# A change to a kernel

A Trainium2 kernel in raw Bass. Each change is traced through the code before it is run; then its result is given, and at the end why.

## The inputs

From the reference program:

~~~python
kernel_name = 'mk_flamingo_gated_d2_seqx_r4_53ba38'
~~~

The reference program's inputs, by name, type and shape:

~~~text
x: float32 [8, 256, 512]
ctx_2048: float32 [8, 256, 512]
mask_Bx1x2048_fk1: float32 [8, 1, 512]
g_xattn: float32 [2]
g_ffn: float32 [2]
L0_xattn_Wq: float32 [256, 256]
L0_xattn_bq: float32 [256]
L0_xattn_Wk: float32 [256, 256]
L0_xattn_bk: float32 [256]
L0_xattn_Wv: float32 [256, 256]
L0_xattn_bv: float32 [256]
L0_ffn_gate_w: float32 [64, 512]
L0_ffn_wg: float32 [64, 512, 192]
L0_ffn_wu: float32 [64, 512, 192]
L0_ffn_wd: float32 [64, 192, 512]
L1_xattn_Wi: float32 [1536, 16]
L1_xattn_bi: float32 [16]
L1_xattn_Wf: float32 [1536, 16]
L1_xattn_bf: float32 [16]
L1_xattn_ln_scale: float32 [512]
L1_ffn_rn_pre1: float32 [512]
L1_ffn_rn_pre2: float32 [512]
L1_ffn_rn_post1: float32 [512]
L1_ffn_rn_post2: float32 [512]
L1_ffn_rn_post: float32 [512]
L1_ffn_w_gate: float32 [512, 2048]
L1_ffn_w_up: float32 [512, 2048]
L1_ffn_w_down: float32 [2048, 512]
L1_ffn_router_w: float32 [512, 8]
L1_ffn_router_scale: float32 [512]
L1_ffn_per_expert_scale: float32 [8]
L1_ffn_we_gate: float32 [8, 512, 256]
L1_ffn_we_up: float32 [8, 512, 256]
L1_ffn_we_down: float32 [8, 256, 512]
~~~

## The kernel

This version passes the check below. Parts that the changes do not touch are left out, as marked.

~~~python
import numpy as np
import concourse.bass as bass
from concourse import mybir
from contextlib import ExitStack
F32 = mybir.dt.float32
BF16 = mybir.dt.bfloat16
I32 = mybir.dt.int32
U32 = mybir.dt.uint32
ALU = mybir.AluOpType
ACT = mybir.ActivationFunctionType
AX = mybir.AxisListType
P = 128
B, C, T = 8, 256, 512
CT = C // P
NT = B * CT
NTOK = B * C
HC = T // P
NH = 16
class Chain:
    def __init__(self, eng, sem, base=0):
        self.eng, self.sem, self.base, self.n = eng, sem, base, 0
    def __call__(self, ins):
        self.n += 1
        ins.then_inc(self.sem, 1)
        self.eng.wait_ge(self.sem, self.base + self.n)
class Room:
# ... lines 27 to 33 left out
    def sb(self, name, shape, dt=F32):
        return self.ctx.enter_context(self.nc.sbuf_tensor(f"{self.tag}_{name}", shape, dt))
    def ps(self, name, shape, dt=F32):
        return self.ctx.enter_context(self.nc.psum_tensor(f"{self.tag}_{name}", shape, dt))
    def sem(self, name):
        self.sems.append(self.nc.alloc_semaphore(f"{self.tag}_{name}"))
        return self.sems[-1]
# ... lines 41 to 65 left out
def constants(nc, K):
    with ExitStack() as ctx:
# ... lines 68 to 73 left out
        def _(pool):
            nc.gpsimd.memset(K["ident"][:], 0.0).then_inc(filled, 1)
            pool.wait_ge(filled, 1)
            nc.gpsimd.affine_select(out=K["ident"][:], in_=K["ident"][:], compare_op=ALU.not_equal, fill=1.0,
                                    base=0, pattern=[[-1, P]], channel_multiplier=1).then_inc(filled, 1)
            pool.wait_ge(filled, 2)
        @block.sync
        def _(sp):
            sp.dma_start(graw[:, 0:2], row_of(K["g_xattn"])).then_inc(gload, 16)
            sp.dma_start(graw[:, 2:4], row_of(K["g_ffn"])).then_inc(gload, 16)
# ... lines 84 to 87 left out
def row_stats(nc, X, tag, eps, rms, mean, rstd, second=None):
    with ExitStack() as ctx:
# ... lines 90 to 93 left out
        dv = r.sem("dv")
# ... lines 95 to 98 left out
        def _(dve):
            with dve.Fori(0, NT) as i:
                ins = nc.vector.bn_stats(st[:, i, :], X[:, i, :])
                ins.then_inc(dv, 1)
            dve.wait_ge(dv, NT)
# ... lines 104 to 123 left out
HD = 16
GH = 4
NG = NH // GH
NN = B * NG
QROWS = ("h", "h", "m", "h", "l", "m")
KROWS = ("h", "m", "h", "l", "h", "m")
NEG = 1000000.0
MROW = 6 * HD
MAXROW = MROW + 9
NROW = MAXROW + 3
VW = HD + 1
# ... lines 135 to 140 left out
def attention(nc, io, X, K, S):
    ident, gate = K["ident"], K["gate"]
    mask8 = io["mask"].rearrange("b a t -> (b a) t")
    with ExitStack() as outer:
# ... lines 145 to 147 left out
        V = o.sb("V", [P, NN, HC * GH * VW])
        row_stats(nc, X, "at_st", 1e-5, False, mean, rstd)
        with ExitStack() as ctx:
# ... lines 151 to 153 left out
            rest = r.sb("rest", [B, T])
            mp = r.sb("mp", [B, 3, T], BF16)
# ... lines 156 to 158 left out
            dv = r.sem("dv")
# ... lines 160 to 172 left out
            def _(sp):
# ... lines 174 to 176 left out
                part = {"h": 0, "m": 1, "l": 2}
                for rows, dst, src in ((QROWS, S["mq"], ap), (KROWS, S["mk"], mp)):
                    view = dst.rearrange("(b g) r t -> b g r t", g=NG)
                    for g in range(NG):
                        for k, w in enumerate(rows):
                            sp.dma_start(view[:, g, k, :], src[:, part[w], :]).then_inc(stored, 16)
# ... lines 183 to 194 left out
        with ExitStack() as ctx:
# ... lines 196 to 201 left out
            tmb = r.sb("tmb", [P, 2, T])
# ... lines 203 to 205 left out
            rest = r.sb("rest", [P, 2, T])
# ... lines 207 to 223 left out
            dv = r.sem("dv")
# ... lines 225 to 229 left out
            def _(sp):
# ... lines 231 to 241 left out
                with sp.Fori(0, B // 2) as i:
                    for u in range(2):
# ... lines 244 to 247 left out
                        sp.dma_start(tmb[:, u, :], mask8[bass.ds(b, 1)].broadcast_to([P, T])).then_inc(in_loaded[u], 16)
# ... lines 249 to 270 left out
            def _(pe):
                pe.wait_ge(wload, 16 * (3 + 4 + 1 + B * HC))
                n = 0
                for k in range(3):
                    for co in range(CT):
                        if n >= 2:
                            pe.wait_ge(evacuated, n - 1)
                        for ci in range(CT):
                            last = nc.tensor.transpose(pt[:, n % 2, ci * P:ci * P + P],
                                                       wraw[:, k, co, ci * P:ci * P + P], ident[:])
                        last.then_inc(transposed, 1)
                        n += 1
                pe.wait_ge(evacuated, n)
                with pe.Fori(0, B // 2) as i:
                    for u in range(2):
# ... lines 286 to 288 left out
                        for ct in range(CT):
                            for k, rhs in enumerate((xn, src)):
                                pe.wait_ge(proj_free, 4 * b + 2 * ct + k + 1)
                                for c in range(CT):
                                    last = nc.tensor.matmul(pq[:, k, :], wT[:, k, c, ct * P:ct * P + P],
                                                            rhs[:, u, c, :], start=(c == 0), stop=(c == CT - 1))
                                last.then_inc(projected, 1)
                        for s in range(HC):
                            pe.wait_ge(vfree, 4 * b + s + 1)
                            for c in range(CT):
                                last = nc.tensor.matmul(pv[:, s % 2, 0:C], src[:, u, c, s * P:s * P + P],
                                                        wT[:, 2, c, :], start=(c == 0), stop=(c == CT - 1))
                            last.then_inc(vproj, 1)
# ... lines 302 to 304 left out
            def _(dve):
# ... lines 306 to 316 left out
                with dve.Fori(0, B // 2) as i:
                    c = Chain(dve, dv, 1 + i * (2 * per))
                    for u in range(2):
                        b = 2 * i + u
                        for ct in range(CT):
                            tile = CT * b + ct
                            c(nc.vector.tensor_scalar(xn[:, u, ct, :], X[:, tile, :],
                                                      mean[:, bass.ds(tile, 1)], rstd[:, bass.ds(tile, 1)],
                                                      ALU.subtract, ALU.mult))
                        dve.sem_inc(normed, 1)
                        dve.wait_ge(in_loaded[u], 32 * i + 32)
                        for ct in range(CT):
                            dve.wait_ge(split_stored[ct], 256 * b + 16)
                            for k in range(2):
                                dve.wait_ge(projected, 4 * b + 2 * ct + k + 1)
                                c(nc.vector.tensor_scalar(full[:, k, :], pq[:, k, :], bcol[:, k, ct:ct + 1],
                                                          HD ** -0.5 if k == 0 else 1.0, ALU.add, ALU.mult))
                                dve.sem_inc(proj_free, 1)
                                c(nc.vector.tensor_tensor(full[:, k, :], full[:, k, :], tmb[:, u, :], ALU.mult))
                                split3(dve, nc, c, [parts[:, ct, k, j, :] for j in range(3)],
                                       rest[:, k, :], full[:, k, :])
                            dve.sem_inc(split_done[ct], 1)
                        dve.sem_inc(in_free[u], 1)
                        for s in range(HC):
                            dve.wait_ge(vproj, 4 * b + s + 1)
                            c(nc.vector.tensor_tensor(vt[:, s % 2, :], pv[:, s % 2, 0:C], bvb[:], ALU.add))
                            dve.sem_inc(vfree, 1)
                            dst = V[:, bass.ds(4 * b, NG), s * GH * VW:(s + 1) * GH * VW]\
                                .rearrange("p g (h w) -> p g h w", h=GH)[:, :, :, 0:HD]
                            c(nc.vector.tensor_scalar(
                                dst, vt[:, s % 2, :].rearrange("p (g h w) -> p g h w", g=NG, h=GH),
                                smc[:, bass.ds(b, 1), s:s + 1].rearrange("p a b -> p (a b)"), None, ALU.mult))
                    assert c.n == 2 * per
# ... lines 350 to 557 stand in the diff
    ident = K["ident"]
    per_tile = owner is None
    with ExitStack() as ctx:
        r = Room(nc, ctx, tag)
        wraw = r.sb("wraw", [P, HC, E])
        grow = r.sb("grow", [E, T]) if per_tile else None
        rsc = r.sb("rsc", [P, HC])
        pre = r.sb("pre", [P, HC])
        xn = r.sb("xn", [P, T])
        xnT = r.sb("xnT", [P, T])
        lg = r.sb("lg", [P, E])
        m8 = r.sb("m8", [P, 8])
        i8 = r.sb("i8", [P, 8], U32)
        if8 = r.sb("if8", [P, 8])
        nm = r.sb("nm", [P, 1])
        e8 = r.sb("e8", [P, TOP])
        esum = r.sb("esum", [P, 1])
        NE = 1 if per_tile else NT
        eq = r.sb("eq", [P, NE, TOP, E])
        eqs = r.sb("eqs", [P, NE, TOP, E])
        pos = r.sb("pos", [P, NE, E])
        t1 = r.sb("t1", [P, NE, E])
# ... lines 580 to 583 left out
        sel = r.sb("sel", [P, E], BF16)
# ... lines 585 to 599 left out
        made = r.sem("made")
# ... lines 601 to 619 left out
        dv = r.sem("dv")
        apart = r.sem("apart")
        block = r.block()
        @block.gpsimd
        def _(pool):
            nc.gpsimd.memset(ones[:], 1.0).then_inc(made, 1)
            nc.gpsimd.memset(upper[:], 1.0).then_inc(made, 1)
            nc.gpsimd.memset(ssum[:], 0.0).then_inc(made, 1)
            nc.gpsimd.memset(zeros[:], 0.0).then_inc(made, 1)
            nc.gpsimd.memset(first[:], 0).then_inc(made, 1)
            pool.wait_ge(made, 5)
            nc.gpsimd.affine_select(out=upper[:], in_=upper[:], compare_op=ALU.is_gt, fill=0.0, base=0,
                                    pattern=[[1, P]], channel_multiplier=-1).then_inc(made, 1)
            nc.gpsimd.iota(ioe[:], [[1, E]], base=0, channel_multiplier=0,
                           allow_small_or_imprecise_dtypes=True).then_inc(made, 1)
            nc.gpsimd.iota(tok[:], [[P, NT]], base=0, channel_multiplier=1).then_inc(made, 1)
            nc.gpsimd.iota(first[:, :, 0], [[0, slots]], base=NTOK, channel_multiplier=1).then_inc(made, 1)
            nc.gpsimd.iota(iob[:], [[1, slots], [0, E]], base=0, channel_multiplier=0,
                           allow_small_or_imprecise_dtypes=True).then_inc(made, 1)
# ... lines 639 to 648 left out
            if per_tile:
                with pool.Fori(0, NT) as i:
                    pool.wait_ge(pair_ready, i + 1)
                    pool.sem_inc(apart, 1)
# ... lines 653 to 661 left out
        def _(sp):
# ... lines 663 to 669 left out
            sp.wait_ge(made, 10)
# ... lines 671 to 675 left out
            with sp.Fori(0, NT) as i:
                sp.wait_ge(normed, i + 1)
                sp.dma_start(S["xg"][bass.ds(P * i, P)], xn[:]).then_inc(stored, 16)
# ... lines 679 to 686 left out
        def _(pe):
            if per_tile:
                pe.wait_ge(loaded, 16)
                gv = grow[:].rearrange("e (p c) -> e c p", c=HC)
                for c in range(HC):
                    last = nc.tensor.transpose(ps_t[:, c * E:c * E + E], gv[:, c, :], ident[0:E, 0:E])
                last.then_inc(wturned, 1)
            pe.wait_ge(made, 10)
            pe.wait_ge(wready, 1)
            xv = xn[:].rearrange("q (p c) -> q c p", c=HC)
            with pe.Fori(0, NT) as i:
                pe.wait_ge(normed, i + 1)
                for c in range(HC):
                    last = nc.tensor.transpose(ps_t[:, c * P:c * P + P], xv[:, c, :], ident[:])
                last.then_inc(turned, 1)
                pe.wait_ge(xT_ready, i + 1)
                for c in range(HC):
                    last = nc.tensor.matmul(ps_l[:, 0:E], xnT[:, c * P:c * P + P], wraw[:, c, :],
                                            start=(c == 0), stop=(c == HC - 1))
                last.then_inc(logits, 1)
                pe.wait_ge(sel_ready, i + 1)
                nc.tensor.matmul(ps_p[:, 0:E], ones[:], ssum[:], start=True, stop=False)
                nc.tensor.matmul(ps_p[:, 0:E], upper[:], sel[:], start=False, stop=True).then_inc(pos_ready, 1)
# ... lines 710 to 713 left out
        def _(act):
            with act.Fori(0, NT) as i:
                act.wait_ge(turned, i + 1)
                nc.scalar.activation(xnT[:], ps_t[:], ACT.Copy).then_inc(xT_ready, 1)
# ... lines 718 to 720 left out
        def _(dve):
            setup = Chain(dve, dv)
            dve.wait_ge(made, 10)
# ... lines 724 to 733 left out
            base = setup.n
            per = PER_TILE_STEPS[per_tile]
            with dve.Fori(0, NT) as i:
# ... lines 737 to 751 left out
                dve.sem_inc(apart, 1)
# ... lines 753 to 761 left out
                dve.sem_inc(apart, 1)
# ... lines 763 to 786 left out
                if scale is not None:
                    g3 = eqs[:, one, :, :].rearrange("p a k e -> p (a k) e")
                    c(nc.vector.tensor_tensor(g3, e3, psb[:].unsqueeze(1).broadcast_to(shape), ALU.mult))
                    dve.sem_inc(apart, 1)
# ... lines 791 to 824 left out
def experts(nc, io, S, tag, I, blocks, table, wg, wu, wd, func, pre, owner=None):
    IC = I // 2
    RING = 4
    AHEAD = 6
    RI = 8
    with ExitStack() as ctx:
# ... lines 831 to 843 left out
        ident = r.sb("id", [P, P])
# ... lines 845 to 848 left out
        made = r.sem("made")
        tabbed = r.sem("tabbed")
        indexed = r.sem("indexed")
        gathered = [r.sem(f"gathered{u}") for u in range(RING)]
        turned = r.sem("turned")
        xT_ready = r.sem("xT_ready")
        w_in = [r.sem(f"w_in{u}") for u in range(RING)]
        d_in = [r.sem(f"d_in{u}") for u in range(RING)]
# ... lines 857 to 863 left out
        added = [r.sem(f"added{u}") for u in range(2)]
        apart = r.sem("apart")
        block = r.block()
        TABBED = 48 if owner is not None else 32
        def schedule(eng, *stages):
            def turn(g, u):
                for s, stage in enumerate(stages):
                    n, past = RING * g + u - s, (u - s) // RING
                    if not isinstance(n, int) or 0 <= n < blocks:
                        stage(n, g + past, (u - s) % RING)
            for j in range(2 * RING):
                turn(j // RING, j % RING)
            with eng.Fori(2, blocks // RING) as g:
                for u in range(RING):
                    turn(g, u)
            for j in range(blocks // RING * RING, blocks + len(stages) - 1):
                turn(j // RING, j % RING)
        @block.gpsimd
        def _(pool):
            nc.gpsimd.memset(ident[:], 0.0).then_inc(made, 1)
            pool.wait_ge(made, 1)
            nc.gpsimd.affine_select(out=ident[:], in_=ident[:], compare_op=ALU.not_equal, fill=1.0,
                                    base=0, pattern=[[-1, P]], channel_multiplier=1).then_inc(made, 1)
            pool.wait_ge(tabbed, TABBED)
            def gather(n, u):
                nc.gpsimd.tensor_copy(idx[:, u, :], tab[:, bass.ds(n, 1), 0]).then_inc(indexed, 1)
                pool.wait_ge(indexed, n + 1)
                if not isinstance(n, int) or n >= RING:
                    pool.wait_ge(turned, n - RING + 1)
# ... lines 893 to 1028 left out
def moe0(nc, io, X, K, S):
    gate = K["gate"]
    E = io["m0_gate_w"].shape[0]
# ... lines 1032 to 1043 left out
        added = r.sem("added")
# ... lines 1045 to 1064 left out
MASKED = -1.0e30
LN_EPS = 1e-6
def mlstm(nc, io, X, K, S):
    ident, gate = K["ident"], K["gate"]
    with ExitStack() as outer:
# ... lines 1070 to 1073 left out
        with ExitStack() as ctx:
# ... lines 1075 to 1092 left out
            mx = r.sb("mx", [NH, C])
# ... lines 1094 to 1109 left out
            made = r.sem("made")
# ... lines 1111 to 1125 left out
            masked = r.sem("masked")
# ... lines 1127 to 1129 left out
            scored = r.sem("scored")
# ... lines 1131 to 1138 left out
            dv = r.sem("dv")
            df = r.sem("df")
            apart = r.sem("apart")
# ... lines 1142 to 1144 left out
            def schedule(eng, prep, chunk, finish):
                for k in range(4):
                    prep(0, 0, 0, k)
                def body(n, u, i, more=True):
                    for k in range(NCH):
                        chunk(n, u, i, k)
                        if more:
                            prep(n + 1, 1 - u, i + u, k)
                    finish(n, u, i)
                with eng.Fori(0, B // 2 - 1) as i:
                    body(2 * i, 0, i)
                    body(2 * i + 1, 1, i)
                body(B - 2, 0, B // 2 - 1)
                body(B - 1, 1, B // 2 - 1, False)
# ... lines 1159 to 1191 left out
                def load(n, u, i):
                    sp.wait_ge(ctx_free[u], i + 1)
                    sp.dma_start(cx[:, u, :, :], vc[n]).then_inc(ctx_in[u], 16)
# ... lines 1195 to 1207 left out
            def _(pe):
                def prep(n, u, i, k):
# ... lines 1210 to 1222 left out
                    if k == 2:
# ... lines 1224 to 1227 left out
                        for c in range(HC):
                            last = nc.tensor.matmul(ps_g[0:64, 0:C], wkv[:, c, :], cT[:, u, c, :],
                                                    start=False, stop=(c == HC - 1))
                        last.then_inc(gated, 1)
                    if k == 3:
                        pe.wait_ge(nM_ready, n + 1)
                        pe.sem_inc(apart, 1)
                        for j, src in enumerate((a, mx)):
                            for ct in range(CT):
                                last = nc.tensor.transpose(ps_g[:, (j * CT + ct) * NH:(j * CT + ct + 1) * NH],
                                                           src[:, ct * P:ct * P + P], ident[0:NH, 0:NH])
                        last.then_inc(cols, 1)
                def chunk(n, u, i, k):
# ... lines 1241 to 1244 left out
                    for j in range(HB):
                        row = slice(DH * j, DH * j + DH)
                        nc.tensor.matmul(ps_s[:, j, C:SW], cT[row, u, k, P:C], qT[row, u, k, P:C],
                                         start=True, stop=True).then_inc(scored, 1)
# ... lines 1249 to 1262 left out
            def _(act):
                def prep(n, u, i, k):
                    if k < 2:
                        for ct in range(CT):
                            act.wait_ge(turned, 4 * n + 2 * k + ct + 1)
                            dst = (qT, cT)[k][:, u, :, ct * P:ct * P + P]
# ... lines 1269 to 1280 left out
                def chunk(n, u, i, k):
                    if k == 0:
                        act.wait_ge(cols_ready, n + 1)
                        act.wait_ge(masked, n + 1)
# ... lines 1285 to 1300 left out
            def _(dve):
                dve.wait_ge(made, 4)
                dve.wait_ge(wload, 16 * 9)
                nc.vector.tensor_tensor(wkv[:], wraw[:, 0], wraw[:, 1], ALU.add).then_inc(summed, 1)
# ... lines 1305 to 1343 left out
                def chunk(n, u, i, k):
                    for j in range(HB):
                        h = HB * k + j
                        dve.wait_ge(scored, NH * n + h + 1)
# ... lines 1348 to 1352 left out
                    if k % 2 == 1:
                        dve.wait_ge(mixed, NH * n + HB * k + HB + 8)
                        half = (k // 2) * 8
                        nc.vector.tensor_copy(hr[:, :, half:half + 8, :].rearrange("p c h w -> p c (h w)"),
                                              ps_h[:, :, 0:8 * HW]).then_inc(h_copied, 1)
                def finish(n, u, i):
# ... lines 1359 to 1388 left out
                    nc.vector.tensor_tensor(x, x, h2, ALU.add).then_inc(done, 1)
                schedule(dve, prep, chunk, finish)
                dve.wait_ge(done, B)
def dense_ffn(nc, io, S, dT):
    I = io["f1_w_gate"].shape[1]
    IC = I // P
    TG = 512
    TT = TG // P
    with ExitStack() as ctx:
# ... lines 1398 to 1405 left out
        ps_o = r.ps("ps_o", [P, TT, 512])
# ... lines 1407 to 1437 left out
        def _(pe):
            def group(q, first):
                for ic in range(IC + 1):
                    if ic < IC:
# ... lines 1442 to 1445 left out
                        for ps, j in ((ps_g, 0), (ps_u, 1)):
                            for c in range(HC):
                                last = nc.tensor.matmul(ps[:, ic % 2, :], w[:, j, c, ic * P:ic * P + P],
                                                        dT[:, c, bass.ds(TG * q, TG)],
                                                        start=(c == 0), stop=(c == HC - 1))
                        last.then_inc(up, 1)
                    if ic > 0:
# ... lines 1453 to 1458 left out
                        for t in range(TT):
                            last = nc.tensor.matmul(ps_o[:, t, :], h[:, (ic - 1) % 2, t * P:t * P + P], wd[:, ic - 1, :],
                                                    start=(ic == 1), stop=(ic == IC))
                        last.then_inc(down, 1)
# ... lines 1463 to 1466 left out
        def _(act):
            with act.Fori(0, NG4) as q:
# ... lines 1469 to 1472 left out
                for t in (0, 2):
                    act.wait_ge(stored[0], 32 * q + 8 * t + 16)
                    nc.scalar.activation(out[:, 0, :], ps_o[:, t, :], ACT.Copy).then_inc(copied[0], 1)
        @block.vector
        def _(dve):
            dve.sem_inc(credit, 2)
            with dve.Fori(0, NG4) as q:
# ... lines 1480 to 1485 left out
                for t in (1, 3):
                    dve.wait_ge(stored[1], 32 * q + 8 * (t - 1) + 16)
                    nc.vector.tensor_copy(out[:, 1, :], ps_o[:, t, :]).then_inc(copied[1], 1)
# ... lines 1489 to 1494 left out
def ffn1(nc, io, X, K, S):
    gate = K["gate"]
    E = io["f1_router_w"].shape[1]
# ... lines 1498 to 1510 left out
    with ExitStack() as outer:
# ... lines 1512 to 1519 left out
        with ExitStack() as ctx:
# ... lines 1521 to 1526 left out
            def _(dve):
                for i in range(NT):
                    dve.wait_ge(m_in[i % 4], 32 * (i // 4) + 32)
                    nc.vector.tensor_tensor(m[:, i, :], m[:, i, :], m1[:, i % 4, :], ALU.add).then_inc(summed, 1)
# ... lines 1531 to 1545 left out
        with ExitStack() as ctx:
            r = Room(nc, ctx, "fs")
            dv = r.sem("dv")
            block = r.block()
            @block.vector
            def _(dve):
                with dve.Fori(0, NT) as i:
                    c = Chain(dve, dv, 3 * i)
                    dd = d[:, bass.ds(i, 1), :].rearrange("p a t -> p (a t)")
                    mm = m[:, bass.ds(i, 1), :].rearrange("p a t -> p (a t)")
                    c(nc.vector.scalar_tensor_tensor(out=dd, in0=dd, scalar=rd[:, bass.ds(i, 1)], in1=post[:, 0, :],
                                                     op0=ALU.mult, op1=ALU.mult))
                    c(nc.vector.scalar_tensor_tensor(out=mm, in0=mm, scalar=rm[:, bass.ds(i, 1)], in1=post[:, 1, :],
                                                     op0=ALU.mult, op1=ALU.mult))
                    c(nc.vector.tensor_tensor(dd, dd, mm, ALU.add))
        row_stats(nc, d, "fn_s", 1e-6, True, mean, rd)
        with ExitStack() as ctx:
            r = Room(nc, ctx, "fx")
            dv = r.sem("dv")
            block = r.block()
            @block.vector
            def _(dve):
                with dve.Fori(0, NT) as i:
                    c = Chain(dve, dv, 2 * i)
                    dd = d[:, bass.ds(i, 1), :].rearrange("p a t -> p (a t)")
                    xx = X[:, bass.ds(i, 1), :].rearrange("p a t -> p (a t)")
                    c(nc.vector.scalar_tensor_tensor(out=dd, in0=dd, scalar=rd[:, bass.ds(i, 1)], in1=post[:, 2, :],
                                                     op0=ALU.mult, op1=ALU.mult))
                    c(nc.vector.scalar_tensor_tensor(out=xx, in0=dd, scalar=gate[:, 3:4], in1=xx,
                                                     op0=ALU.mult, op1=ALU.add))
BLOCKS1 = (2 * NTOK - 8) // P + 8
def scratch(nc):
    d = {}
    def dram(name, shape, dt=F32):
        d[name] = nc.dram_tensor(f"scr_{name}", shape, dt, kind="Internal").ap()
    dram("qs", [NN, 3, HD, GH, T], BF16)
# ... lines 1582 to 1588 stand in the diff
    dram("y1", [NTOK + P, T])
    dram("table0", [P, 64, 2], I32)
    dram("nm", [NH, C])
    d["nm1"] = d["nm"].rearrange("(a h) s -> a (h s)", a=1)
    dram("table1", [P, BLOCKS1, 2], I32)
    dram("owner", [1, BLOCKS1], I32)
    dram("dn", [NT, P, T])
    return d
def program(nc, io, out):
    with ExitStack() as ctx:
        X = ctx.enter_context(nc.sbuf_tensor("residual", [P, NT, T], F32))
        K = {"ident": ctx.enter_context(nc.sbuf_tensor("ident", [P, P], F32)),
             "gate": ctx.enter_context(nc.sbuf_tensor("gate", [P, 4], F32)),
             "g_xattn": io["g_xattn"], "g_ffn": io["g_ffn"]}
        S = scratch(nc)
        load_x(nc, io["x"].rearrange("b (c p) t -> (b c) p t", p=P), X)
        constants(nc, K)
        attention(nc, io, X, K, S)
        moe0(nc, io, X, K, S)
        mlstm(nc, io, X, K, S)
        ffn1(nc, io, X, K, S)
        store_x(nc, out.rearrange("b (c p) t -> (b c) p t", p=P), X)
# ... lines 1611 to 1637 left out
~~~

## The check

Each version is built for the chip and then run in the instruction-level simulator with its race detector on. The run must end, and the outputs must be finite and agree with the reference within bounds. A version can fail by a data race, a semaphore race, a deadlock, NaN or inf, wrong values, a read of memory that it has not written, or a refusal by the build. The simulator fills memory that was never written with NaN and refuses most reads of bytes that still belong to an earlier tile. The race detector takes semaphore waits and drains, with what follows from them, as order. Queue order serves between TensorE's matmuls and transposes, except in the row-tile case below; on another engine it does not order a compute instruction's write after an earlier compute instruction's read, whatever the distance. It also counts as data races, when nothing orders them, two engines on one PSUM bank and 32-partition quadrant, reads included; two matmuls from different row tiles of one tiling mode into one bank and quadrant; and two Pool instructions in which different Q7 cores both read or both write the same 16 partitions, the cores being counted from each operand's start partition. A wait on an engine's compute instruction covers its earlier compute instructions. Most reads of SBUF or PSUM bytes last written under another tensor's name are refused, padding included.

## Change 1, to the kernel above

~~~diff
--- before.py
+++ after.py
@@ -350,208 +350,263 @@
         attend(nc, io, X, K, S, V)
 def attend(nc, io, X, K, S, V):
     ident, gate = K["ident"], K["gate"]
+    RING = 4
+    NI = NN // 2
     with ExitStack() as ctx:
         r = Room(nc, ctx, "sm")
-        Q = r.sb("Q", [P, 2, GH, T], BF16)
-        Kk = r.sb("K", [P, 2, GH, T], BF16)
+        Q = r.sb("Q", [P, RING, GH, T], BF16)
+        Kk = r.sb("K", [P, RING, GH, T], BF16)
         negm = r.sb("negm", [P, 2, GH * HC])
-        mrow = r.sb("mrow", [GH * HC, P])
+        mrow = r.sb("mrow", [GH * HC, 2, P])
         mrest = r.sb("mrest", [GH * HC, P])
         mparts = r.sb("mparts", [GH * HC, 2, 3, P], BF16)
         Pe = r.sb("P", [P, 4, 2, T])
         Vg = r.sb("Vg", [P, 2, HC, GH, 32])
-        O = r.sb("O", [P, 2, T])
+        O = r.sb("O", [P, 4, T])
         rden = r.sb("rden", [P, T])
-        On = r.sb("On", [P, 2, T])
-        tmb = r.sb("tmb", [P, T])
-        res = r.sb("res", [P, T])
-        dsel = r.sb("dsel", [P, P])
+        tmb = r.sb("tmb", [P, 2, T])
+        res = r.sb("res", [P, 2, T])
+        dsel = r.sb("dsel", [P, 2, P])
         sel = r.sb("sel", [P, 2, P])
         ps_m = r.ps("ps_m", [P, 2, 512])
         ps_s = r.ps("ps_s", [P, 2, 2, 512])
         ps_o = r.ps("ps_o", [P, 512])
         ps_x = r.ps("ps_x", [P, 512])
         made = r.sem("made")
-        stacked = [r.sem(f"stacked{u}") for u in range(2)]
-        stack_free = [r.sem(f"stack_free{u}") for u in range(2)]
+        stacked = [r.sem(f"stacked{u}") for u in range(RING)]
         m_scored = r.sem("m_scored")
         m_read = r.sem("m_read")
         m_turned = r.sem("m_turned")
+        m_copied = r.sem("m_copied")
+        cut = r.sem("cut")
         m_split = r.sem("m_split")
         m_stored = r.sem("m_stored")
-        m_sent = r.sem("m_sent")
-        m_rows = [r.sem(f"m_rows{u}") for u in range(2)]
+        m_rows = [r.sem(f"m_rows{u}") for u in range(RING)]
         scored = r.sem("scored")
         exped = r.sem("exped")
         v_ready = r.sem("v_ready")
         valued = r.sem("valued")
         o_copied = r.sem("o_copied")
         den_out = r.sem("den_out")
-        x_read = r.sem("x_read")
-        o_normed = r.sem("o_normed")
+        reciped = r.sem("reciped")
         picked = r.sem("picked")
-        tm_loaded = r.sem("tm_loaded")
-        tm_free = r.sem("tm_free")
-        added = r.sem("added")
-        dv = r.sem("dv")
+        num_read = r.sem("num_read")
+        tm_loaded = [r.sem(f"tm_loaded{u}") for u in range(2)]
+        masked = r.sem("masked")
+        finished = r.sem("finished")
         apart = r.sem("apart")
         block = r.block()
-        def schedule(eng, maxima, rest):
-            maxima(0, 0, 0)
-            with eng.Fori(0, NN // 2 - 1) as i:
-                maxima(2 * i + 1, 1, i)
-                rest(2 * i, 0, i)
-                maxima(2 * i + 2, 0, i + 1)
-                rest(2 * i + 1, 1, i)
-            maxima(NN - 1, 1, NN // 2 - 1)
-            rest(NN - 2, 0, NN // 2 - 1)
-            rest(NN - 1, 1, NN // 2 - 1)
+        def steps(eng, step):
+            for j in range(2 * RING):
+                step(j, j // RING, j % RING)
+            with eng.Fori(2, NN // RING) as g:
+                for u in range(RING):
+                    step(RING * g + u, g, u)
+            for j in range(NN, NN + 4):
+                step(j, j // RING, j % RING)
+        def within(n, lo, hi):
+            return not isinstance(n, int) or lo <= n < hi
         @block.gpsimd
         def _(pool):
             nc.gpsimd.memset(dsel[:], 0.0).then_inc(made, 1)
             nc.gpsimd.memset(sel[:], 0.0).then_inc(made, 1)
             nc.gpsimd.memset(Vg[:], 0.0).then_inc(made, 1)
             pool.wait_ge(made, 3)
-            v = dsel[:].rearrange("p (j d) -> p j d", j=GH)
-            nc.gpsimd.affine_select(out=v, in_=v, compare_op=ALU.not_equal, fill=1.0, base=-HD,
-                                    pattern=[[-32, GH], [0, 32]], channel_multiplier=1).then_inc(made, 1)
             for q in range(2):
+                v = dsel[:, q, 64 * q:64 * q + 64].rearrange("p (j d) -> p j d", j=GH)
+                nc.gpsimd.affine_select(out=v, in_=v, compare_op=ALU.not_equal, fill=1.0, base=-HD,
+                                        pattern=[[-32, GH], [0, HD]], channel_multiplier=1).then_inc(made, 1)
                 v = sel[:, q, 64 * q:64 * q + 64].rearrange("p (j d) -> p j d", j=GH)
                 nc.gpsimd.affine_select(out=v, in_=v, compare_op=ALU.not_equal, fill=1.0, base=0,
                                         pattern=[[-32, GH], [-1, HD]], channel_multiplier=1).then_inc(made, 1)
-            for u in range(2):
-                pool.sem_inc(stack_free[u], 1)
-            for s, k in ((m_read, 1), (m_sent, 2), (exped, 2), (valued, 2), (o_copied, 1), (x_read, 1),
-                         (o_normed, 2), (tm_free, 1)):
-                pool.sem_inc(s, k)
-            def maxima(n, u, i):
-                pool.wait_ge(m_split, n + 1)
-                pool.sem_inc(apart, 1)
-                pool.dma_start(S["mx"][u].rearrange("j k p -> k j p"), mparts[:, u, :, :]).then_inc(m_stored, 16)
-                pool.wait_ge(m_stored, 16 * n + 16)
-                pool.sem_inc(m_sent, 1)
-                pool.dma_start(Q[MAXROW:NROW, u, :, :].rearrange("p h t -> p (h t)"),
-                               S["mx"][u].rearrange("j k p -> j (k p)")).then_inc(m_rows[u], 16)
-            def rest(n, u, i):
-                if u == 0:
-                    pool.wait_ge(tm_free, i + 1)
+            pool.wait_ge(made, 7)
+            def step(j, g, u):
+                q = j - 1
+                if within(q, 0, NN):
+                    pool.wait_ge(m_copied, q + 1)
+                    c = Chain(pool, cut, 4 * q)
+                    w = (u - 1) % RING
+                    m, mp = mrow[:, w % 2, :], [mparts[:, w % 2, k, :] for k in range(3)]
+                    c(nc.gpsimd.tensor_copy(mp[0], m))
+                    c(nc.gpsimd.tensor_tensor(mrest[:], m, mp[0], ALU.subtract))
+                    c(nc.gpsimd.tensor_copy(mp[1], mrest[:]))
+                    c(nc.gpsimd.tensor_tensor(mp[2], mrest[:], mp[1], ALU.subtract))
+                    pool.sem_inc(m_split, 1)
+                    turn = g + (u - 1) // RING
+                    if within(q, RING, NN):
+                        pool.wait_ge(m_rows[w], 16 * turn)
                     pool.sem_inc(apart, 1)
-                    pool.dma_start(tmb[:], S["mrep"][bass.ds(i, 1)].broadcast_to([P, T])).then_inc(tm_loaded, 16)
-            schedule(pool, maxima, rest)
+                    pool.dma_start(S["mx"][w].rearrange("j k p -> k j p"), mparts[:, w % 2, :, :])\
+                        .then_inc(m_stored, 16)
+                    pool.wait_ge(m_stored, 16 * q + 16)
+                    pool.sem_inc(apart, 1)
+                    pool.dma_start(Q[MAXROW:NROW, w, :, :].rearrange("p h t -> p (h t)"),
+                                   S["mx"][w].rearrange("j k p -> j (k p)")).then_inc(m_rows[w], 16)
+                    if within(q, 2, NN):
+                        pool.wait_ge(valued, 4 * q - 4)
+                    nc.gpsimd.tensor_copy(Vg[:, w % 2, :, :, 0:VW],
+                                          V[:, bass.ds(q, 1), :].rearrange("p a (s h w) -> p (a s) h w", s=HC, h=GH))\
+                      .then_inc(v_ready, 1)
+                if u % 2 == 1 and within(j, 5, NN + 4):
+                    i, b = 2 * g + u // 2 - 2, (u // 2) % 2
+                    pool.wait_ge(num_read, i + 1)
+                    pool.wait_ge(tm_loaded[b], 16 * (g - 1 + (u // 2 - 2) // 2 + 1) + 16)
+                    nc.gpsimd.tensor_tensor(res[:, b, :], res[:, b, :], tmb[:, b, :], ALU.mult).then_inc(masked, 1)
+                    pool.wait_ge(masked, i + 1)
+                    x = X[:, bass.ds(i, 1), :].rearrange("p a t -> p (a t)")
+                    nc.gpsimd.tensor_tensor(x, x, res[:, b, :], ALU.add).then_inc(finished, 1)
+            steps(pool, step)
+            pool.wait_ge(finished, NI)
         @block.sync
         def _(sp):
-            with sp.Fori(0, NN // 2) as i:
-                for u in range(2):
-                    n = 2 * i + u
-                    sp.wait_ge(stack_free[u], i + 1)
-                    for j in range(6):
-                        for dst, name, rows in ((Q, "qs", QROWS), (Kk, "ks", KROWS)):
-                            part = {"h": 0, "m": 1, "l": 2}[rows[j]]
-                            sp.dma_start(dst[HD * j:HD * j + HD, u, :, :], S[name][n, part]).then_inc(stacked[u], 16)
-                    for h in range(GH):
-                        sp.dma_start(Q[MROW:MROW + 9, u, h, :], S["mq"][n]).then_inc(stacked[u], 16)
-                        sp.dma_start(Kk[MROW:MROW + 12, u, h, :], S["mk"][n]).then_inc(stacked[u], 16)
-        STACK = 16 * (12 + 2 * GH)
-        READS = GH * HC + 1
+            def load(q, w):
+                for k in range(6):
+                    for dst, name, rows in ((Q, "qs", QROWS), (Kk, "ks", KROWS)):
+                        part = {"h": 0, "m": 1, "l": 2}[rows[k]]
+                        sp.dma_start(dst[HD * k:HD * k + HD, w, :, :], S[name][q, part]).then_inc(stacked[w], 16)
+                for dst, name, rows in ((Q, "mq", 9), (Kk, "mk", 12)):
+                    sp.dma_start(dst[MROW:MROW + rows, w, :, :],
+                                 S[name][q].unsqueeze(1).broadcast_to([rows, GH, T])).then_inc(stacked[w], 16)
+            for q in range(RING):
+                load(q, q)
+            def step(j, g, u):
+                if u % 2 == 0 and within(j, 4, NN + 4):
+                    i, b = 2 * g + u // 2 - 2, (u // 2) % 2
+                    if within(i, 2, NI):
+                        sp.wait_ge(finished, i - 1)
+                    sp.dma_start(tmb[:, b, :], S["mrep"][bass.ds(i, 1)].broadcast_to([P, T]))\
+                      .then_inc(tm_loaded[b], 16)
+                q = j + 2
+                if within(q, RING, NN):
+                    sp.wait_ge(scored, 8 * q - 24)
+                    load(q, (u + 2) % RING)
+            for j in range(2 * RING):
+                step(j, j // RING, j % RING)
+            with sp.Fori(2, NN // RING - 1) as g:
+                for u in range(RING):
+                    step(RING * g + u, g, u)
+            for j in range(NN - RING, NN + 4):
+                step(j, j // RING, j % RING)
+        STACK = 16 * (12 + 2)
         @block.tensor
         def _(pe):
-            pe.wait_ge(made, 6)
-            def maxima(n, u, i):
-                pe.wait_ge(stacked[u], STACK * i + STACK)
+            pe.wait_ge(made, 7)
+            def maxima(n, g, u, half):
+                for k in (2 * half, 2 * half + 1):
+                    h, t = k // HC, k % HC
+                    if k == 0:
+                        pe.wait_ge(stacked[u], STACK * g + STACK)
+                    if not isinstance(n, int) or n > 0 or k >= 2:
+                        pe.wait_ge(m_read, GH * HC * n + k - 1)
+                    nc.tensor.matmul(ps_m[:, k % 2, :], Q[0:MAXROW, u, h, t * P:t * P + P],
+                                     Kk[0:MAXROW, u, h, :], start=True, stop=True).then_inc(m_scored, 1)
+            def values(n, w, s):
+                pe.wait_ge(exped, 8 * n + 2 * s + 2)
+                if s == 0:
+                    pe.wait_ge(v_ready, n + 1)
+                    if within(n, 1, NN):
+                        pe.wait_ge(o_copied, n)
                 for h in range(GH):
-                    for t in range(HC):
-                        k = h * HC + t
-                        pe.wait_ge(m_read, READS * n + max(k - 1, 0) + 1)
-                        nc.tensor.matmul(ps_m[:, k % 2, :], Q[0:MAXROW, u, h, t * P:t * P + P],
-                                         Kk[0:MAXROW, u, h, :], start=True, stop=True).then_inc(m_scored, 1)
-                pe.wait_ge(m_read, READS * n + GH * HC + 1)
-                nc.tensor.transpose(ps_m[0:GH * HC, 0, 0:P], negm[:, u, :], ident[:]).then_inc(m_turned, 1)
-            def values(n, u, s):
-                pe.wait_ge(exped, 8 * n + 2 * s + 4)
-                for h in range(GH):
-                    last = nc.tensor.matmul(ps_o[32 * h:32 * h + 32, :], Vg[:, u, s, h, :],
+                    last = nc.tensor.matmul(ps_o[32 * h:32 * h + 32, :], Vg[:, w % 2, s, h, :],
                                             Pe[:, 2 * (s % 2) + h // 2, h % 2, :],
                                             start=(s == 0), stop=(s == HC - 1), skip_group_check=True)
                 last.then_inc(valued, 1)
-            def rest(n, u, i):
-                pe.wait_ge(m_rows[u], 16 * i + 16)
-                pe.wait_ge(v_ready, n + 1)
-                for s in range(HC):
-                    for hp in range(2):
-                        pe.wait_ge(exped, 8 * n + 2 * s + hp + 1)
+            def step(j, g, u):
+                n, w = j - 2, (u - 2) % RING
+                i = 2 * g + u // 2 - 2
+                for half in range(8):
+                    s, hp = half // 2, half % 2
+                    if within(j, 0, NN):
+                        maxima(j, g, u, half)
+                    if within(n, 0, NN):
+                        if half == 0:
+                            pe.wait_ge(m_rows[w], 16 * (g + (u - 2) // RING) + 16)
+                        if not isinstance(n, int) or n > 0 or half >= 2:
+                            pe.wait_ge(exped, 8 * n + half - 1)
                         for h in range(2):
                             last = nc.tensor.matmul(ps_s[:, hp, h, :],
-                                                    Kk[0:NROW, u, 2 * hp + h, s * P:s * P + P],
-                                                    Q[0:NROW, u, 2 * hp + h, :], start=True, stop=True)
+                                                    Kk[0:NROW, w, 2 * hp + h, s * P:s * P + P],
+                                                    Q[0:NROW, w, 2 * hp + h, :], start=True, stop=True)
                         last.then_inc(scored, 1)
-                    if s == 0:
-                        pe.wait_ge(o_copied, n + 1)
-                    else:
-                        values(n, u, s - 1)
-                values(n, u, HC - 1)
-                pe.sem_inc(stack_free[u], 1)
-                pe.wait_ge(o_copied, n + 2)
-                pe.wait_ge(x_read, 3 * i + u + 1)
-                nc.tensor.matmul(ps_x[:], dsel[:], O[:, u, :], start=True, stop=True).then_inc(den_out, 1)
-                if u == 1:
-                    pe.wait_ge(o_normed, n + 3)
-                    nc.tensor.matmul(ps_x[:], sel[:, 0, :], On[:, 0, :], start=True, stop=False)
-                    nc.tensor.matmul(ps_x[:], sel[:, 1, :], On[:, 1, :], start=False, stop=True).then_inc(picked, 1)
-            schedule(pe, maxima, rest)
+                    if half == 1 and within(j - 1, 0, NN):
+                        pe.wait_ge(m_read, GH * HC * j)
+                        if u % 2 == 0 and within(j, 6, NN + 4):
+                            pe.wait_ge(num_read, i)
+                        elif u % 2 == 1 and within(j, 5, NN + 4):
+                            pe.wait_ge(reciped, 4 * i + 4)
+                        elif j >= 2:
+                            pe.wait_ge(m_copied, j - 1)
+                        nc.tensor.transpose(ps_x[0:GH * HC, 0:P], negm[:, (u - 1) % 2, :], ident[:]).then_inc(m_turned, 1)
+                    if half == 1 and within(j - 3, 0, NN):
+                        values(j - 3, (u - 3) % RING, HC - 1)
+                    elif hp == 1 and half > 1 and within(n, 0, NN):
+                        values(n, w, s - 1)
+                    if half == 3 and within(j, 4, NN + 4):
+                        if within(j - 1, 0, NN):
+                            pe.wait_ge(m_copied, j)
+                        if u % 2 == 0:
+                            pe.wait_ge(o_copied, 2 * i + 2)
+                            for q in range(2):
+                                last = nc.tensor.matmul(ps_x[:], dsel[:, q, :], O[:, 2 * (u // 2 % 2) + q, :],
+                                                        start=(q == 0), stop=(q == 1))
+                            last.then_inc(den_out, 1)
+                        elif within(j, 5, NN + 4):
+                            pe.wait_ge(reciped, 4 * i + 4)
+                            for q in range(2):
+                                last = nc.tensor.matmul(ps_x[:], sel[:, q, :], O[:, 2 * (u // 2 % 2) + q, :],
+                                                        start=(q == 0), stop=(q == 1))
+                            last.then_inc(picked, 1)
+            steps(pe, step)
         @block.scalar
         def _(act):
-            def maxima(n, u, i):
-                return
-            def rest(n, u, i):
-                for s in range(HC):
-                    act.wait_ge(valued, 4 * n + s + 1)
-                    for hp in range(2):
-                        act.wait_ge(scored, 8 * n + 2 * s + hp + 1)
+            def step(j, g, u):
+                n = j - 2
+                for half in range(8):
+                    s, hp = half // 2, half % 2
+                    if within(n, 0, NN):
+                        if hp == 0 and (not isinstance(n, int) or n > 0 or s >= 2):
+                            act.wait_ge(valued, 4 * n + s - 1)
+                        act.wait_ge(scored, 8 * n + half + 1)
                         nc.scalar.activation(Pe[:, 2 * (s % 2) + hp, :, :], ps_s[:, hp, :, :], ACT.Exp)\
                           .then_inc(exped, 1)
-                act.wait_ge(valued, 4 * n + HC + 2)
-                act.wait_ge(o_normed, n + 1)
-                nc.scalar.activation(O[:, u, :], ps_o[:], ACT.Copy).then_inc(o_copied, 1)
-            schedule(act, maxima, rest)
+                    if half == 1 and within(j - 1, 0, NN):
+                        act.wait_ge(m_turned, j)
+                        if within(j - 1, 2, NN):
+                            act.wait_ge(m_split, j - 2)
+                        nc.scalar.activation(mrow[:, (u - 1) % 2, :], ps_x[0:GH * HC, 0:P], ACT.Copy)\
+                          .then_inc(m_copied, 1)
+                    if half == 1 and within(j - 3, 0, NN):
+                        act.wait_ge(valued, 4 * (j - 3) + 4)
+                        if within(j - 3, 4, NN):
+                            act.wait_ge(picked, 2 * g + (u - 3) // 2 - 1)
+                        nc.scalar.activation(O[:, (u - 3) % 4, :], ps_o[:], ACT.Copy).then_inc(o_copied, 1)
+            steps(act, step)
         @block.vector
         def _(dve):
-            dve.wait_ge(made, 6)
-            def maxima(n, u, i):
-                for k in range(GH * HC):
-                    dve.wait_ge(m_scored, GH * HC * n + k + 1)
-                    nc.vector.tensor_reduce(negm[:, u, k:k + 1], ps_m[:, k % 2, :], AX.X, ALU.max, negate=True)\
-                      .then_inc(m_read, 1)
-                nc.vector.tensor_copy(Vg[:, u, :, :, 0:VW],
-                                      V[:, bass.ds(n, 1), :].rearrange("p a (s h w) -> p (a s) h w", s=HC, h=GH))\
-                  .then_inc(v_ready, 1)
-                dve.wait_ge(m_turned, n + 1)
-                nc.vector.tensor_copy(mrow[:], ps_m[0:GH * HC, 0, 0:P]).then_inc(m_read, 1)
-                dve.wait_ge(m_read, READS * n + READS + 1)
-                dve.wait_ge(m_sent, n + 1)
-                c = Chain(dve, dv, 4 * n)
-                mp = [mparts[:, u, j, :] for j in range(3)]
-                c(nc.vector.tensor_copy(mp[0], mrow[:]))
-                c(nc.vector.tensor_tensor(mrest[:], mrow[:], mp[0], ALU.subtract))
-                c(nc.vector.tensor_copy(mp[1], mrest[:]))
-                c(nc.vector.tensor_tensor(mp[2], mrest[:], mp[1], ALU.subtract))
-                dve.sem_inc(m_split, 1)
-            def rest(n, u, i):
-                dve.wait_ge(den_out, n + 1)
-                nc.vector.reciprocal(rden[:], ps_x[:]).then_inc(x_read, 1)
-                dve.wait_ge(x_read, 3 * i + u + 2)
-                nc.vector.tensor_tensor(On[:, u, :], O[:, u, :], rden[:], ALU.mult).then_inc(o_normed, 1)
-                dve.wait_ge(o_normed, n + 3)
-                if u == 1:
-                    dve.wait_ge(picked, i + 1)
-                    dve.wait_ge(tm_loaded, 16 * i + 16)
-                    nc.vector.scalar_tensor_tensor(out=res[:], in0=ps_x[:], scalar=gate[:, 0:1], in1=tmb[:],
-                                                   op0=ALU.mult, op1=ALU.mult).then_inc(x_read, 1)
-                    dve.wait_ge(x_read, 3 * i + 4)
-                    dve.sem_inc(tm_free, 1)
-                    x = X[:, bass.ds(i, 1), :].rearrange("p a t -> p (a t)")
-                    nc.vector.tensor_tensor(x, x, res[:], ALU.add).then_inc(added, 1)
-                    dve.wait_ge(added, i + 1)
-            schedule(dve, maxima, rest)
+            def step(j, g, u):
+                i, b = 2 * g + u // 2 - 2, (u // 2) % 2
+                for half in range(8):
+                    if within(j, 0, NN):
+                        if half == 0 and within(j, 2, NN):
+                            dve.wait_ge(m_turned, j - 1)
+                        for k in (2 * half, 2 * half + 1):
+                            dve.wait_ge(m_scored, GH * HC * j + k + 1)
+                            nc.vector.tensor_reduce(negm[:, u % 2, k:k + 1], ps_m[:, k % 2, :], AX.X, ALU.max,
+                                                    negate=True).then_inc(m_read, 1)
+                    if u % 2 == 0 and half >= 4 and within(j, 4, NN + 4):
+                        dve.wait_ge(den_out, i + 1)
+                        if within(i, 1, NI):
+                            dve.wait_ge(num_read, i)
+                        q = slice((half - 4) * P, (half - 3) * P)
+                        nc.vector.reciprocal(rden[:, q], ps_x[:, q]).then_inc(reciped, 1)
+                    if u % 2 == 1 and half == 5 and within(j, 5, NN + 4):
+                        dve.wait_ge(picked, i + 1)
+                        dve.wait_ge(reciped, 4 * i + 4)
+                        if within(i, 2, NI):
+                            dve.wait_ge(finished, i - 1)
+                        nc.vector.scalar_tensor_tensor(out=res[:, b, :], in0=ps_x[:], scalar=gate[:, 0:1],
+                                                       in1=rden[:], op0=ALU.mult, op1=ALU.mult).then_inc(num_read, 1)
+            steps(dve, step)
 BIG = 1048576.0
 MAGIC = 12582912.0
 def route(nc, io, X, K, S, tag, E, TOP, logit_w, mean, rstd, table, slots, dense=None, scale=None, owner=None):
@@ -1582,7 +1637,7 @@
     dram("ks", [NN, 3, HD, GH, T], BF16)
     dram("mq", [NN, 9, T], BF16)
     dram("mk", [NN, 12, T], BF16)
-    dram("mx", [2, 3, GH * HC, P], BF16)
+    dram("mx", [4, 3, GH * HC, P], BF16)
     dram("mrep", [NT, T])
     dram("xg", [NTOK + P, T])
     dram("y0", [NTOK + P, T])
~~~

### Trace

1. Hunks, in order.
   - Buffers: Q and Kk go from 2 to 4 slots. mrow, tmb, res and dsel become double, and O gets 4 slots. On is gone. PSUM stays ps_m 2 banks, ps_s 4, ps_o 1, ps_x 1.
   - Semaphores: x_read, o_normed, stack_free, m_sent, tm_free, added and dv go. m_copied, cut, reciped, num_read, masked and finished come.
   - `steps` runs j = 0..7 unrolled, g = 2..7 as a loop, j = 32..35 unrolled.
   - Pool: the split, both mx DMAs, the Vg copy, the mask and the residual add.
   - sp: loads two steps ahead, plus tmb.
   - PE: the transpose moves from ps_m to ps_x; ps_x also takes dsel and sel sums.
   - Act: exp, mrow copy, O copy. DVE: maxima, reciprocal in quarters, res.
   - DRAM mx grows to 4 slots.

2. Space and operands. Q and Kk take 4·4·512·2 = 16384 B each, 16 KiB more together. With Pe 16384, O 8192 and the rest, the room is about 77 KB beside X (32 KiB) and V (34 KiB), far under 208 KiB. PSUM is exactly 8 banks. Pool operands (mrow, mrest, mparts, V, Vg, res, tmb, X) are all SBUF. The Trainium skill says GpSimd cannot touch PSUM; ps_x is read only by Act and DVE, so that rule holds.

3. Selectors. `base=-HD`, pattern `[[-32, GH], [0, HD]]` puts 1 at p = 32j+16, column 64q+16j+d: the denominator row of each head. sel puts 1 at p = 32j+d. Three memsets and four selects give made = 7, which PE and Pool await. The values fit `in0=ps_x * gate * rden`.

4. sp. Load q into slot q%4 waits `scored, 8 * q - 24` = 8(q-3), all scores of occupant q-4; q=4 awaits 8. Stacked counts 12+2 DMAs = 224 per turn, and PE awaits 224g+224. A new turn is issued only after the old turn's wait, so increments of two turns never mix. tmb i awaits finished ≥ i-1, which covers i-2. The j loop splits 0..7, 8..27, 28..35, and q=32 is cut off by `within`.

5. Pool, maxima side. At q=0 it awaits m_copied 1; at q=7, 8. `cut` advances 4 per q. For q=4, turn=1 and m_rows[0] ≥ 16, so the earlier reader of mx[0] is done. mparts[w%2] was last read by the store of q-2, already awaited through m_stored. Rows 105..107 of Q slot w were last read by scores of q-4 at PE step q-2; m_copied q+1 follows m_turned q+1, a PE instruction issued in step q+1, so those reads are covered. Vg: `valued, 4 * q - 4` covers n=q-2.

6. Pool, residual side. i = 2g+u//2-2: j=5 gives 0, j=35 gives 15. The tm_loaded formula reduces to 16g: i=0 and i=1 at g=1 await 16, i=2 awaits 32. num_read, masked and finished order res and X. DVE rewrites res[b] only after finished ≥ i-1. These close.

7. Act and PE, score side. ps_s half needs exped 8n+half-1, the reader two halves back. Pe needs valued 4n+s-1, the reader of s-2. ps_o at s=0 needs o_copied n. ps_m k needs m_read 16n+k-1. mrow needs m_split j-2, reader q-2. O slot q%4 needs picked floor((j-5)/2): j=7 gives 1, which is the pick of pair 0. All counts match their increments. A trip through step 9 shows no cycle: PE's transpose awaits reciped 12 from DVE step 8, which needs den_out 3 from PE step 8 half 3, already issued.

8. ps_x, one bank with three kinds of PE writes. Does each write follow the last read?
   - Transpose, even j ≥ 6: `pe.wait_ge(num_read, i)`, with i=(j-4)/2. At j=8, i=2: pair 1's sum has been read.
   - Transpose, odd j ≥ 5: reciped 4i+4, all four quarters read.
   - Transpose, j=2..4: m_copied j-1.
   - Den sum, even j, half 3: `m_copied, j` and `o_copied, 2 * i + 2`.
   - Pick, odd j: reciped 4i+4.

   The den sum carries no num_read wait of its own. In steps 4..32 it leans on the transpose's wait at half 1.

9. Does that hold in the tail? The transpose block, wait included, stands under `if half == 1 and within(j - 1, 0, NN)`. At j=32, j-1=31 and num_read ≥ 14 is awaited: fine. At j=33 there is no transpose; the pick of i=14 has its own reciped 60. At j=34, j-1=33 is outside, so `pe.wait_ge(num_read, i)` with i=15 is never emitted. The m_copied wait is skipped as well. The den sum of i=15 then writes all of ps_x[:] after only `o_copied` ≥ 32.

10. The conflicting access: DVE at step 33, half 5, executes `in0=ps_x[:]` for i=14, incrementing num_read to 15. Could another chain order it before the j=34 write? PE's waits after the pick of step 33:
    - exped, up to 256, in values and scores: increments from Act, whose own waits are valued, scored, picked and m_turned, all PE's, and m_split, up to 30, from Pool step 30, before Pool's wait on num_read 15.
    - o_copied 32: Act again, awaiting valued 128 and picked 14, PE's own.
    - v_ready 32 and m_rows for n=31: emitted earlier in step 33, and from Pool step 32, before Pool's wait on num_read 15.
    - reciped: 60 in step 33, incremented by DVE before the num_read instruction. A count of 64 is awaited only at j=35, after the write.

    Nothing carries num_read 15 to PE. The DVE read and the PE write cover the same bytes, same bank, every quadrant.

11. Would timing hide it? Between the pick and the den sum PE still has several score and value matmuls of n=31, each behind an exp, so the read would normally finish and the values would come out right. The detector, however, takes only waits and drains, with what follows from them, as order between PE and DVE, not timing. The Trainium skill also names a TensorE write and a VectorE read of one bank × quadrant as a collision that must be guarded by a semaphore.

12. Remaining places. rden: DVE's `num_read, i` before the reciprocal covers the previous reader. negm: m_turned j-1 covers the transpose of j-2. j=35's pick has reciped 64. The end of Pool awaits finished 16. No hang appears: the tail waits picked 16, num_read 16 and finished 16 are all reached.

13. Weighing: loops, counts and values look sound, and a hang or wrong value is not found. The single fault is the missing wait at j=34, present on every schedule as an unordered PE write against a DVE read of ps_x. The forecast is a data race in PSUM.

Verdict before the run: it fails with a data race (chance of passing: 6 in 100).

### Result

The version failed with a data race.

~~~text
PsumBankConflict: PSUM bank conflict (core 0): PE WRITE(sm_ps_x) and the earlier DVE READ(sm_ps_x) both use PSUM bank 7, partitions 0-31, and nothing orders them: the earlier instruction is DVE instruction #945 and engine PE is only synchronized with DVE instructions through #944.
Prior Instruction I-4398 : DVE TensorScalarPtr wait:S[sm_finished]>=13 out=[dt.float32@sm_res_set:[[1024, 128], [1, 512]]] in=[dt.float32@sm_ps_x_set:[[512, 128], [1, 512]], dt.float32@gate_set:[[4, 128], [1, 1]], dt.float32@sm_rden_set:[[512, 128], [1, 512]]] op0=AluOpType.mult reverse0=False op1=AluOpType.mult reverse1=False apply_transpose=False is_tensor_scalar_addr=False is_scalar_tensor_tensor=True is_tensor_tensor_scan=False negate_second_output=False  update:S[sm_num_read]++1
Current Instruction I-3306 :  PE Matmult wait:S[sm_o_copied]>=32 out=[dt.float32@sm_ps_x_set:[[512, 128], [1, 512]]] in=[dt.float32@sm_O_set+1024:[[2048, 128], [1, 512]], dt.float32@sm_dsel_set:[[256, 128], [1, 128]]] start_tensor_calc=True stop_tensor_calc=False tile_size=(128, 128) tile_position=(0, 0) 
~~~

## Trying a fix

Steps 9 and 10 found it: DVE #945, waiting `sm_finished` >= 13, is the i=14 read of `ps_x`; PE's write waiting `sm_o_copied` >= 32 is the i=15 `dsel` sum. The sum needs its own `num_read` wait, outside the transpose guard.

~~~diff
--- before.py
+++ after.py
@@ -547,4 +547,6 @@
                         if u % 2 == 0:
                             pe.wait_ge(o_copied, 2 * i + 2)
+                            if within(i, 1, NI):
+                                pe.wait_ge(num_read, i)
                             for q in range(2):
                                 last = nc.tensor.matmul(ps_x[:], dsel[:, q, :], O[:, 2 * (u // 2 % 2) + q, :],
~~~

At j=34 PE now awaits num_read 15, incremented by the i=14 read itself. That read needs picked 15, reciped 60 and finished 13, all produced without the new sum, so no cycle forms. For i=1..14 the wait repeats one already met at half 1, and i=0 has no earlier read. No space or increment count changes. The j=35 pick keeps reciped 64; the remaining risk is a wrong value in output not yet compared. Chance of passing: 91 in 100.

The patched version passed the check.

The check passes, and the patch cures the fault: PE's i=15 sum now follows the i=14 read. It gives up only that overlap at j=34, since i=1..14 already had the order at half 1. The forecast's "i=0 has no earlier read" is false of `ps_x` as a whole: Act had read it for `mrow`, which `m_copied` 4 covers at j=4. The patched version was not run on a chip. The code shows no other place to mend.

## Why change 1 failed

The deciding rule is that two engines on one PSUM bank and quadrant need a semaphore order. It comes from the check's rules and from the Trainium skill's PSUM page, which reports `PSUM_COLLISION` and wrong data on real overlap.

Before the change, `pe.wait_ge(x_read, 3 * i + u + 1)` stood before every denominator matmul; at u=0 it covered the previous pair's read. The chip hazard is real, but whether the two accesses would overlap in time was not tested.

The trace in hindsight. Steps 9 and 10 decided it, and the runs bear them out. Step 8 errs in "In steps 4..32 it leans on the transpose's wait": `num_read` is awaited from j=6, while at j=4 the transpose awaits `m_copied` 3 and no pick has yet been made. Step 11's "the values would come out right" is a timing guess that no run tested. The patched version differs from the failing one in the `num_read` wait before the denominator sum alone, so the other moves of change 1 stand in a version that passes.

To carry over. When a pipelined schedule drops a per-write wait in favour of one inside another stage's guard, trace the drain steps in which that stage is off and check that each write of the shared PSUM bank is still ordered, by its own wait or through another chain, after the other engines' earlier accesses to it.
